# A change to a kernel

A Trainium2 kernel in raw Bass. Each change is traced through the code before it is run; then its result is given, and at the end why.

## The inputs

The reference program's inputs, by name, type and shape:

~~~text
dense_ctx: float32 [1024, 16]
ids: int32 [1024, 32]
tbl_0: float32 [125000, 32]
tbl_1: float32 [12500, 32]
tbl_2: float32 [1000, 32]
tbl_3: float32 [1000, 32]
tbl_4: float32 [1000, 32]
tbl_5: float32 [125000, 32]
tbl_6: float32 [12500, 32]
tbl_7: float32 [125000, 32]
tbl_8: float32 [1250, 32]
tbl_9: float32 [1000, 32]
tbl_10: float32 [12500, 32]
tbl_11: float32 [1250, 32]
tbl_12: float32 [1250, 32]
tbl_13: float32 [1000, 32]
tbl_14: float32 [125000, 32]
tbl_15: float32 [125000, 32]
tbl_16: float32 [1250, 32]
tbl_17: float32 [1000, 32]
tbl_18: float32 [125000, 32]
tbl_19: float32 [1000, 32]
tbl_20: float32 [12500, 32]
tbl_21: float32 [1000, 32]
tbl_22: float32 [1250, 32]
tbl_23: float32 [12500, 32]
tbl_24: float32 [1250, 32]
tbl_25: float32 [12500, 32]
tbl_26: float32 [1000, 32]
tbl_27: float32 [1250, 32]
tbl_28: float32 [125000, 32]
tbl_29: float32 [1000, 32]
tbl_30: float32 [1250, 32]
tbl_31: float32 [12500, 32]
W_top1: float32 [272, 512]
b_top1: float32 [512]
W_top2: float32 [512, 256]
b_top2: float32 [256]
W_top3: float32 [256, 1]
L0_rec_filter_0: float32 [1, 1024, 128]
L0_rec_filter_1: float32 [1, 4096, 128]
~~~

## The kernel

This version passes the check below. Parts that the changes do not touch are left out, as marked.

~~~python
from contextlib import ExitStack
import concourse.bass as bass
from concourse import mybir
F32 = mybir.dt.float32
F32R = mybir.dt.float32r
I32 = mybir.dt.int32
ALU = mybir.AluOpType
ACT = mybir.ActivationFunctionType
AX_X = mybir.AxisListType.X
P = 128
B = 1024
F = 32
D = 32
N = 128
DQ = 4
COLS = DQ * P
# ... lines 17 to 41 stand in the diff
def build_program(nc, ids, tables, w1a, w1b, w2, selectors, identity, dense, wt1, wt1d, b1, wt2, b2, wt3, out):
    with ExitStack() as ctx:
        def sb(name, shape, dt=F32):
            return ctx.enter_context(nc.sbuf_tensor(name, shape, dt))
        def sem(name):
            return ctx.enter_context(nc.semaphore(name))
        ids_all = sb("ids_all", [P, TILES, F], I32)
        ids_now = sb("ids_now", [P, 2, F], I32)
# ... lines 50 to 115 stand in the diff
        top_made, top_act, top_dve, y_out = sem("top_made"), sem("top_act"), sem("top_dve"), sem("y_out")
        block = ctx.enter_context(nc.Block())
        def has(i, inner, ahead):
            return inner or 0 <= i + ahead < BLOCKS
        def run_steps(engine, step, unroll, first, last):
            for i in range(-2, first):
                step(i, i, False)
# ... lines 123 to 129 stand in the diff
            sp.dma_start(ids_all[:], ids).then_inc(ids_in, 16)
            sp.dma_start(sel_raw, selectors).then_inc(sel_in, 16)
            sp.dma_start(ident_raw, identity).then_inc(ident_in, 16)
            sp.dma_start(w1a_raw, w1a).then_inc(w1_in, 16)
            sp.dma_start(w1b_raw, w1b).then_inc(w1_in, 16)
            sp.dma_start(w2_raw, w2).then_inc(w2_in, 16)
# ... lines 136 to 157 stand in the diff
            sp.wait_ge(y_out, 16)
        @block.gpsimd
        def _(pool):
# ... lines 161 to 165 left out
            def gather(f, parity):
                pool.indirect_dma_start(rows[:, parity, f, :], None, tables[f],
                                        bass.IndirectOffsetOnAxis(ids_now[:, parity, f:f + 1], 0)
                                        ).then_inc(gathered[parity], 16)
# ... lines 170 to 184 stand in the diff
                    t = (i - r) // PER_TILE + tile_ahead
                else:
# ... lines 187 to 206 stand in the diff
                            pool.wait_ge(cleared1, tiles + 1)
# ... lines 208 to 214 stand in the diff
            run_steps(pool, step, 16, 16, 48)
        @block.scalar
        def _(act):
            act.wait_ge(sel_in, 16)
            act.activation(sel[:], sel_raw, ACT.Copy).then_inc(sel_ready, 1)
            act.wait_ge(ident_in, 16)
            act.activation(ident[:], ident_raw, ACT.Copy).then_inc(sel_ready, 1)
            act.wait_ge(w1_summed, 1)
# ... lines 223 to 251 stand in the diff
                                act.wait_ge(gathered[tile2 % 2], 16 * F * (n_tile // 2 + 1))
                            else:
                                act.wait_ge(gathered[tile2 % 2], (i - r) * F + 16 * F * (tile2 // 2 + 1))
                            if not isinstance(i, int) or i + 2 >= 1:
                                act.wait_ge(turned, i + 2)
                            else:
                                act.wait_ge(zeros_set, 1)
                            d0 = DQ * (k2 % PER_TILE)
# ... lines 260 to 282 stand in the diff
                act.activation(h1[:, n, 0:COLS], bank[:, n, :], ACT.Relu, bias=b1_sb[:, n:n + 1]).then_inc(top_act, 1)
            for n in range(2):
                act.wait_ge(top_made, 8 + n + 1)
                act.activation(h2[:, n, 0:COLS], bank[:, n, :], ACT.Relu, bias=b2_sb[:, n:n + 1]).then_inc(top_act, 1)
# ... lines 287 to 289 left out
        def _(dve):
# ... lines 291 to 293 left out
            dve.tensor_tensor(w1a_raw, w1a_raw, w1b_raw, ALU.add).then_inc(w1_summed, 1)
            dve.wait_ge(w1_hi, 2)
            dve.wait_ge(w1_summed, 1)
            dve.tensor_tensor(w1_l[:], w1a_raw[:, 0:4, :], w1_h[:].bitcast(F32), ALU.subtract).then_inc(w1_ready, 1)
            dve.tensor_tensor(w1_e[0:32, :], w1a_raw[0:32, 4, :], w1_e[0:32, :].bitcast(F32),
# ... lines 299 to 315 stand in the diff
                for a in tiles:
                    n = 5 * (i + ahead) + a
                    dve.wait_ge(rotated, n + 1)
                    if a == 0:
                        dve.wait_ge(base_ready, i + ahead + 1)
                    g = a // 2
                    wait_count(dve, pair_used, 3 * (i + ahead - 1) + g + 1)
                    if a == 4:
                        dve.wait_ge(pair_lo_ready[0], i + ahead + 1)
# ... lines 325 to 334 stand in the diff
                                      ).then_inc(pair_lo_ready[g], 1)
# ... lines 336 to 352 stand in the diff
                else:
                    dve.wait_ge(out2_summed, i - 1)
                    dve.scalar_tensor_tensor(flat_run, source, 0.0, flat_run, ALU.max, ALU.add
# ... lines 356 to 418 stand in the diff
                dve.tensor_scalar(h1[:, n, COLS:B], bank[:, 4 + n, :], b1_sb[:, n:n + 1], 0.0,
                                  ALU.add, ALU.max).then_inc(top_dve, 1)
            for n in range(2):
                dve.wait_ge(top_made, 10 + n + 1)
                dve.tensor_scalar(h2[:, n, COLS:B], bank[:, 2 + n, :], b2_sb[:, n:n + 1], 0.0,
                                  ALU.add, ALU.max).then_inc(top_dve, 1)
            dve.wait_ge(top_made, 14)
            dve.tensor_copy(y_row[:, COLS:B], bank[0:1, 5, :]).then_inc(top_dve, 1)
# ... lines 427 to 444 stand in the diff
                pe.matmul(acc, wl, hi, start=False, stop=False)
                return pe.matmul(acc, wh, lo, start=False, stop=stop)
            def pair_products(i, inner, ahead, g):
                if not has(i, inner, ahead):
                    return
                k = i + ahead
                acc = bank[:, ACC1, :]
                if g == 0:
                    wait_count(pe, cur_ready, k)
                    if isinstance(k, int) and k == 0:
                        pe.wait_ge(w1_ready, 3)
                pe.wait_ge(pair_hi_ready, 3 * k + g + 1)
                pe.wait_ge(pair_lo_ready[g], k + 1)
                if g < 2:
                    for a in (2 * g, 2 * g + 1):
                        mm = split_product(acc, w1_h[:, a, :], w1_l[:, a, :], pair_hi[:, a, :], pair_lo[:, a, :],
                                           a == 0, False)
# ... lines 462 to 533 stand in the diff
                    acc, m = bank[:, 4 * half + n, :], slice(P * n, P * n + P)
                    pe.matmul(acc, wt1_sb[:, 0, m], feat1[:, cols], start=True, stop=False)
                    pe.matmul(acc, wt1_sb[:, 1, m], feat2[:, cols], start=False, stop=False)
                    pe.matmul(acc, wt1d_sb[:, m], dense_sb[:, cols], start=False, stop=True).then_inc(top_made, 1)
            for half, done in ((0, top_act), (1, top_dve)):
# ... lines 539 to 541 left out
                cols = slice(COLS * half, COLS * half + COLS)
                for n in range(2):
                    acc = bank[:, 2 * half + n, :]
                    for c in range(4):
                        mm = pe.matmul(acc, wt2_sb[:, c, P * n:P * n + P], h1[:, c, cols], start=(c == 0), stop=(c == 3))
                    mm.then_inc(top_made, 1)
            for half, done in ((0, top_act), (1, top_dve)):
                pe.wait_ge(done, 6)
                for c in range(2):
                    mm = pe.matmul(bank[0:1, 4 + half, :], wt3_sb[:, c:c + 1], h2[:, c, COLS * half:COLS * half + COLS],
                                   start=(c == 0), stop=(c == 1))
                mm.then_inc(top_made, 1)
def layouts():
# ... lines 555 to 563 left out
    first[:, 4], second[:, 4] = m16 * F + m16 + 16, (m16 + 16) * F + m16
    sel = np.zeros((P, N_SEL, P), np.float32)
    for half in (0, 32):
        sel[half + m, SEL_BASE, r] = 1.0
# ... lines 568 to 575 stand in the diff
    import concourse.bacc as bacc
    from concourse.bass_utils import run_bass_kernel_spmd
    first, second, sel, eye = layouts()
    f0 = np.asarray(inputs["L0_rec_filter_0"])[0]
    f1 = np.asarray(inputs["L0_rec_filter_1"])[0]
    w1a = f0[first]
    w1b = f0[second]
# ... lines 583 to 590 stand in the diff
        **{f"tbl_{f}": np.asarray(inputs[f"tbl_{f}"]) for f in range(F)},
        "w1a": w1a, "w1b": w1b, "w2": w2, "selectors": sel, "identity": eye,
        "dense": np.asarray(inputs["dense_ctx"]).T,
# ... lines 594 to 609 left out
~~~

## The check

Each version is built for the chip and then run in the instruction-level simulator with its race detector on. The run must end, and the outputs must be finite and agree with the reference within bounds. A version can fail by a data race, a semaphore race, a deadlock, NaN or inf, wrong values, a read of memory that it has not written, or a refusal by the build. The simulator fills memory that was never written with NaN and refuses most reads of bytes that still belong to an earlier tile.

## Change 1, to the kernel above

~~~diff
--- before.py
+++ after.py
@@ -17,25 +17,16 @@
 TILES = B // P
 PER_TILE = D // DQ
 BLOCKS = TILES * PER_TILE
-FT = 8
-GROUP = P // FT
-X_TILES = F // FT
-CH = 4
-UNITS = X_TILES * FT // CH
-Z_RING = 4
+GROUP = 4
+GROUPS = F // GROUP // 2
+SLOTS = 2 * DQ
 DENSE = 16
 H1, H2 = 512, 256
-LAYER2_SPLIT = "PDPFPDPF"
-SUM1_AT = 4
-GATHER_AT = (2, 2, 6, 6)
+SUM1_AT, CUR_LOW_AT = 6, 5
+GATHER_AT = (1, 3, 5, 7)
 PAIR_SPLIT = "DP"
-SEL_BASE, SEL_ROT, SEL_REP = 0, 1, 6
-N_SEL = SEL_REP + X_TILES
-SPREAD = (16 * 2 * (CH - 1), 16 * 2 * CH)
-SPLIT_UNITS = [s for s in range(UNITS) if LAYER2_SPLIT[s] != "F"]
-F_UNITS = [s for s in range(UNITS) if LAYER2_SPLIT[s] == "F"]
-def rank(s, kinds):
-    return sum(LAYER2_SPLIT[t] in kinds for t in range(s))
+SEL_BASE, SEL_ROT = 0, 1
+N_SEL = 6
 def wait_count(engine, semaphore, count):
     if not (isinstance(count, int) and count <= 0):
         engine.wait_ge(semaphore, count)
@@ -50,66 +41,72 @@
         rows = sb("rows", [P, 2, F, D])
         split_rows = sb("split_rows", [P, DQ, P], F32R)
         x_pair = sb("x_pair", [P, COLS], F32R)
-        x_rep = sb("x_rep", [P, 2, COLS], F32R)
+        x_rows = sb("x_rows", [P, 4, F, DQ])
         base = sb("base", [P, COLS])
         pair_z = sb("pair_z", [P, 4, COLS])
         pair_hi = sb("pair_hi", [P, 4, COLS], F32R)
         pair_lo = sb("pair_lo", [P, 4, COLS], F32R)
         last_hl = sb("last_hl", [P, COLS], F32R)
-        cur_rep = sb("cur_rep", [P, 2, FT, COLS])
-        z = sb("z", [P, Z_RING, CH, COLS])
-        z_h = sb("z_h", [P, Z_RING - 1, CH, COLS], F32R)
-        z_l = sb("z_l", [P, Z_RING - 1, CH, COLS], F32R)
+        cur = sb("cur", [P, 2, COLS])
+        cur_h = sb("cur_h", [P, 2, DQ, P], F32R)
+        cur_l = sb("cur_l", [P, 2, DQ, P], F32R)
+        work = sb("work", [P, 7 * B])
+        scaled_sum = sb("scaled_sum", [P, 2, COLS])
+        halves = sb("halves", [P, DQ, 2, N])
+        out2 = sb("out2", [P, DQ, N])
         run1 = sb("run1", [P, DQ, P])
         run2 = sb("run2", [P, DQ, P])
+        feat2_rows = sb("feat2_rows", [P, TILES, N])
         feat1 = sb("feat1", [P, B])
         feat2 = sb("feat2", [P, B])
         w1_h = sb("w1_h", [P, 4, N], F32R)
         w1_l = sb("w1_l", [P, 4, N], F32R)
         w1_e = sb("w1_e", [P, N], F32R)
-        w2_h = sb("w2_h", [P, len(SPLIT_UNITS), CH, N], F32R)
-        w2_l = sb("w2_l", [P, len(SPLIT_UNITS), CH, N], F32R)
-        w2_f = sb("w2_f", [P, max(1, len(F_UNITS)), CH, N])
+        w2_h = sb("w2_h", [P, F, N], F32R)
+        w2_l = sb("w2_l", [P, F, N], F32R)
         sel = sb("sel", [P, N_SEL, P], F32R)
         ident = sb("ident", [P, P], F32R)
         b1_sb = sb("b1_sb", [P, H1 // P])
         b2_sb = sb("b2_sb", [P, H2 // P])
         wt3_sb = sb("wt3_sb", [P, H2 // P])
-        flat = z[:, :, :, :].rearrange("p a c q -> p (a c q)")
-        n2, ns, n1 = UNITS * CH * N, N_SEL * P, 5 * N
-        w2_raw = flat[:, 0:n2].rearrange("p (c n) -> p c n", n=N)
-        sel_raw = flat[:, n2:n2 + ns].rearrange("p (c n) -> p c n", n=P)
-        w1a_raw = flat[:, n2 + ns:n2 + ns + n1].rearrange("p (c n) -> p c n", n=N)
-        w1b_raw = flat[:, n2 + ns + n1:n2 + ns + 2 * n1].rearrange("p (c n) -> p c n", n=N)
-        ident_raw = flat[:, n2 + ns + 2 * n1:n2 + ns + 2 * n1 + P]
-        h1 = flat[:, 0:4 * B].rearrange("p (c b) -> p c b", c=4)
-        h2 = flat[:, 4 * B:6 * B].rearrange("p (c b) -> p c b", c=2)
-        y_row = flat[0:1, 6 * B:7 * B]
-        crf = cur_rep[:, :, :, :].rearrange("p a c q -> p (a c q)")
-        wt1_sb = crf[:, 0:1024].rearrange("p (c n) -> p c n", c=2)
-        wt1d_sb = crf[0:DENSE, 1024:1536]
-        dense_sb = crf[0:DENSE, 1536:2560]
-        wt2_sb = crf[:, 2560:3584].rearrange("p (c n) -> p c n", c=4)
+        wt1_sb = sb("wt1_sb", [P, 2, H1])
+        wt1d_sb = sb("wt1d_sb", [DENSE, H1])
+        dense_sb = sb("dense_sb", [DENSE, B])
+        wt2_sb = sb("wt2_sb", [P, 4, H2])
+        ns, n1 = N_SEL * P, 5 * N
+        w2_raw = work[:, 0:F * N].rearrange("p (c n) -> p c n", n=N)
+        at = F * N
+        sel_raw = work[:, at:at + ns].rearrange("p (c n) -> p c n", n=P)
+        w1a_raw = work[:, at + ns:at + ns + n1].rearrange("p (c n) -> p c n", n=N)
+        w1b_raw = work[:, at + ns + n1:at + ns + 2 * n1].rearrange("p (c n) -> p c n", n=N)
+        ident_raw = work[:, at + ns + 2 * n1:at + ns + 2 * n1 + P]
+        scaled = work[:, 0:4 * B].rearrange("p (a g n) -> p a g n", a=2, g=GROUPS)
+        chain = work[:, 4 * B:6 * B].rearrange("p (d j n) -> p d j n", d=DQ, j=GROUP)
+        partial = work[:, 6 * B:7 * B].rearrange("p (a n) -> p a n", a=2)
+        h1 = work[:, 0:4 * B].rearrange("p (c b) -> p c b", c=4)
+        h2 = work[:, 4 * B:6 * B].rearrange("p (c b) -> p c b", c=2)
+        y_row = work[0:1, 6 * B:7 * B]
         bank = ctx.enter_context(nc.psum_tensor("bank", [P, 8, COLS], F32))
-        ACC2, ACC1, TURN, REP, ROT = 0, 2, 3, 4, 6
+        U_SCALED, U_CHAINED, ACC1, TURN, ROT = 0, 2, 4, 5, 6
         ids_in = sem("ids_in")
         w1_in, w2_in, sel_in, ident_in = sem("w1_in"), sem("w2_in"), sem("sel_in"), sem("ident_in")
         zeros_set = sem("zeros_set")
         sel_ready, w1_summed, w1_hi, w1_ready = sem("sel_ready"), sem("w1_summed"), sem("w1_hi"), sem("w1_ready")
-        w2_hi, w2_lo, w2_plain = sem("w2_hi"), sem("w2_lo"), sem("w2_plain")
+        w2_hi, w2_lo = sem("w2_hi"), sem("w2_lo")
         ids_copied = sem("ids_copied")
         gathered = [sem("gathered_even"), sem("gathered_odd")]
         staged_hi, staged_lo = sem("staged_hi"), sem("staged_lo")
-        turned, x_pair_ready, x_rep_ready = sem("turned"), sem("x_pair_ready"), sem("x_rep_ready")
+        turned, x_pair_ready, x_rows_ready = sem("turned"), sem("x_pair_ready"), sem("x_rows_ready")
         base_made, base_ready = sem("base_made"), sem("base_ready")
         rotated, paired = sem("rotated"), sem("paired")
         pair_hi_ready = sem("pair_hi_ready")
         pair_lo_ready = [sem("pair_lo0_ready"), sem("pair_lo1_ready"), sem("pair_lo2_ready")]
         pair_used = sem("pair_used")
-        cur_ready, cur_summed, cur_spread = sem("cur_ready"), sem("cur_summed"), [sem("cur_spread_low"), sem("cur_spread_high")]
-        repeated, z_ready, z_hi_ready = sem("repeated"), sem("z_ready"), sem("z_hi_ready")
-        lo_by_dve, lo_by_pool = sem("lo_by_dve"), sem("lo_by_pool")
-        z_used, out2_summed = sem("z_used"), sem("out2_summed")
+        cur_ready, cur_hi_ready, cur_lo_ready, cur_summed = sem("cur_ready"), sem("cur_hi_ready"), sem("cur_lo_ready"), sem("cur_summed")
+        u_scaled_made, u_chained_made = sem("u_scaled_made"), sem("u_chained_made")
+        group_scaled, partial_made, scaled_summed = sem("group_scaled"), sem("partial_made"), sem("scaled_summed")
+        chained, chains_halved, out2_made, out2_summed = sem("chained"), sem("chains_halved"), sem("out2_made"), sem("out2_summed")
+        rows_turned, feat2_ready = sem("rows_turned"), sem("feat2_ready")
         folded1, folded2 = sem("folded1"), sem("folded2")
         halved1, halved2, cleared1 = sem("halved1"), sem("halved2"), sem("cleared1")
         top_in, bias_in = sem("top_in"), sem("bias_in")
@@ -123,7 +120,7 @@
             with engine.Fori(first // unroll, last // unroll) as q:
                 for r in range(unroll):
                     step(q * unroll + r, r, True)
-            for i in range(last, BLOCKS):
+            for i in range(last, BLOCKS + 1):
                 step(i, i, False)
         @block.sync
         def _(sp):
@@ -136,22 +133,10 @@
             sp.dma_start(b1_sb[:], b1).then_inc(bias_in, 16)
             sp.dma_start(b2_sb[:], b2).then_inc(bias_in, 16)
             sp.dma_start(wt3_sb[:], wt3).then_inc(bias_in, 16)
-            def spread(k, parity):
-                sp.wait_ge(cur_ready, k + 1)
-                for c in range(1, FT):
-                    n = P - GROUP * c
-                    sp.dma_start(cur_rep[0:n, parity, c, :], cur_rep[GROUP * c:P, parity, 0, :]).then_inc(cur_spread[c // CH], 16)
-                    sp.dma_start(cur_rep[n:P, parity, c, :], cur_rep[0:GROUP * c, parity, 0, :]).then_inc(cur_spread[c // CH], 16)
-            for k in range(4):
-                spread(k, k % 2)
-            with sp.Fori(2, BLOCKS // 2) as q:
-                for r in range(2):
-                    spread(q * 2 + r, r)
-            sp.wait_ge(z_ready, UNITS * BLOCKS)
-            sp.dma_start(wt1_sb, wt1).then_inc(top_in, 16)
-            sp.dma_start(wt1d_sb, wt1d).then_inc(top_in, 16)
-            sp.dma_start(dense_sb, dense).then_inc(top_in, 16)
-            sp.dma_start(wt2_sb, wt2).then_inc(top_in, 16)
+            sp.dma_start(wt1_sb[:], wt1).then_inc(top_in, 16)
+            sp.dma_start(wt1d_sb[:], wt1d).then_inc(top_in, 16)
+            sp.dma_start(dense_sb[:], dense).then_inc(top_in, 16)
+            sp.dma_start(wt2_sb[:], wt2).then_inc(top_in, 16)
             sp.wait_ge(top_act, 2 * 3 + 1)
             sp.wait_ge(top_dve, 2 * 3 + 1)
             sp.dma_start(out, y_row).then_inc(y_out, 16)
@@ -170,15 +155,24 @@
             take_ids(0, 0)
             for f in range(F):
                 gather(f, 0)
-            def pair_low(i, inner, g):
-                if PAIR_SPLIT[g] == "P" and has(i, inner, 1):
-                    pool.wait_ge(pair_hi_ready, 3 * (i + 1) + g + 1)
+            def pair_low(i, inner, g, ahead):
+                if PAIR_SPLIT[g] == "P" and has(i, inner, ahead):
+                    pool.wait_ge(pair_hi_ready, 3 * (i + ahead) + g + 1)
                     pool.tensor_tensor(pair_lo[:, 2 * g:2 * g + 2, :], pair_z[:, 2 * g:2 * g + 2, :],
                                        pair_hi[:, 2 * g:2 * g + 2, :].bitcast(F32), ALU.subtract
                                        ).then_inc(pair_lo_ready[g], 1)
+            def sum_scaled(k, d):
+                n = DQ * k + d
+                pool.wait_ge(group_scaled, GROUPS * (n + 1))
+                wait_count(pool, scaled_summed, n)
+                pool.tensor_tensor(partial, scaled[:, d % 2, 0:2, :], scaled[:, d % 2, 2:4, :], ALU.add
+                                   ).then_inc(partial_made, 1)
+                wait_count(pool, chained, 4 * GROUPS * (n - 2) + GROUP)
+                pool.wait_ge(partial_made, n + 1)
+                pool.tensor_tensor(scaled_sum[:, d % 2, :], partial[:, 0, :], partial[:, 1, :], ALU.add
+                                   ).then_inc(scaled_summed, 1)
             def step(i, r, inner):
                 tile_ahead = (r + 10) // PER_TILE
-                t = i + (PER_TILE * tile_ahead - r) if isinstance(i, int) else None
                 parity, group = tile_ahead % 2, (r + 2) % PER_TILE
                 fetch = inner or tile_ahead < TILES
                 if inner:
@@ -187,20 +181,27 @@
                     t = tile_ahead
                 if fetch and group == 0:
                     wait_count(pool, staged_lo, PER_TILE * (t - 1))
+                    wait_count(pool, x_rows_ready, PER_TILE * (t - 1))
                     wait_count(pool, gathered[parity], 16 * F * (t // 2) if isinstance(t, int)
                                else 8 * F * (t - parity))
                     pool.wait_ge(ids_in, 16)
                     take_ids(t, parity)
-                pair_low(i, inner, 0)
-                for s in range(UNITS):
-                    if LAYER2_SPLIT[s] == "P" and has(i, inner, 0):
-                        n_hi = rank(UNITS, "PD") * i + rank(s, "PD") + 1
-                        pool.wait_ge(z_hi_ready, n_hi)
-                        pool.tensor_tensor(z_l[:, s % Z_RING], z[:, s % Z_RING],
-                                           z_h[:, s % Z_RING].bitcast(F32), ALU.subtract
-                                           ).then_inc(lo_by_pool, 1)
+                for s in range(SLOTS):
+                    if s % 2 == 0 and s >= 2 and has(i, inner, 0):
+                        sum_scaled(i, s // 2 - 1)
                     if s == 0:
-                        pair_low(i, inner, 1)
+                        if has(i, inner, -1):
+                            sum_scaled(i - 1, DQ - 1)
+                    if s == 2:
+                        pair_low(i, inner, 1, 1)
+                    if s == 7:
+                        pair_low(i, inner, 0, 2)
+                    if s == CUR_LOW_AT and has(i, inner, 1):
+                        pool.wait_ge(cur_hi_ready, i + 2)
+                        wait_count(pool, u_chained_made, 4 * GROUPS * i)
+                        pool.tensor_tensor(cur_l[:, 1 - r % 2].rearrange("p d b -> p (d b)"), cur[:, 1 - r % 2],
+                                           cur_h[:, 1 - r % 2].rearrange("p d b -> p (d b)").bitcast(F32), ALU.subtract
+                                           ).then_inc(cur_lo_ready, 1)
                     if s == SUM1_AT and has(i, inner, 1):
                         if (r + 1) % PER_TILE == 0:
                             tiles = (i - r) // PER_TILE + (r + 1) // PER_TILE if inner else (i + 1) // PER_TILE
@@ -208,7 +209,7 @@
                         wait_count(pool, cur_summed, i + 1)
                         pool.wait_ge(cur_ready, i + 2)
                         run = run1[:].rearrange("p d b -> p (d b)")
-                        pool.tensor_tensor(run, run, cur_rep[:, 1 - r % 2, 0, :], ALU.add).then_inc(cur_summed, 1)
+                        pool.tensor_tensor(run, run, cur[:, 1 - r % 2], ALU.add).then_inc(cur_summed, 1)
                     for n in range(4):
                         if GATHER_AT[n] == s and fetch:
                             gather(4 * group + n, parity)
@@ -223,29 +224,41 @@
             act.activation(w1_h[:], w1a_raw[:, 0:4, :], ACT.Copy).then_inc(w1_hi, 1)
             act.activation(w1_e[:], w1a_raw[:, 4, :], ACT.Copy).then_inc(w1_hi, 1)
             act.wait_ge(w2_in, 16)
-            for n, s in enumerate(SPLIT_UNITS):
-                act.activation(w2_h[:, n], w2_raw[:, CH * s:CH * s + CH, :], ACT.Copy).then_inc(w2_hi, 1)
-            def pair_high(i, inner, g):
-                if has(i, inner, 1):
-                    n = 3 * (i + 1) + g
+            for n in range(2):
+                act.activation(w2_h[:, 16 * n:16 * n + 16, :], w2_raw[:, 16 * n:16 * n + 16, :], ACT.Copy).then_inc(w2_hi, 1)
+            def pair_high(i, inner, g, ahead=1):
+                if has(i, inner, ahead):
                     if g < 2:
-                        act.wait_ge(paired, 5 * (i + 1) + 2 * g + 2)
+                        act.wait_ge(paired, 5 * (i + ahead) + 2 * g + 2)
                         act.activation(pair_hi[:, 2 * g:2 * g + 2, :], pair_z[:, 2 * g:2 * g + 2, :],
                                        ACT.Copy).then_inc(pair_hi_ready, 1)
                     else:
                         act.wait_ge(paired, 5 * (i + 1) + 5)
                         act.activation(last_hl[:], pair_z[:, 0, :], ACT.Copy).then_inc(pair_hi_ready, 1)
+            def scale_groups(i, r, inner, s):
+                if not has(i, inner, 0):
+                    return
+                d = s // 2
+                n = DQ * i + d
+                if s == 0 and isinstance(i, int) and i == 0:
+                    act.wait_ge(w2_lo, 2)
+                    act.wait_ge(w1_ready, 3)
+                if s % 2 == 0:
+                    wait_count(act, partial_made, n - 1)
+                if s == 0:
+                    act.wait_ge(x_rows_ready, i + 1)
+                for g in (2 * (s % 2), 2 * (s % 2) + 1):
+                    act.wait_ge(u_scaled_made, GROUPS * n + g + 1)
+                    for j in range(GROUP):
+                        f = GROUP * g + j
+                        mul = act.activation(scaled[:, d % 2, g, N * j:N * j + N], bank[:, U_SCALED + g % 2, N * j:N * j + N],
+                                             ACT.Copy, scale=x_rows[:, r % 4, f, d:d + 1])
+                    mul.then_inc(group_scaled, 1)
             def step(i, r, inner):
                 k2, tile2 = r + 2, (r + 2) // PER_TILE
-                pair_high(i, inner, 0)
-                for s in range(UNITS):
-                    if LAYER2_SPLIT[s] != "F" and has(i, inner, 0):
-                        act.wait_ge(z_ready, UNITS * i + s + 1)
-                        act.activation(z_h[:, s % Z_RING], z[:, s % Z_RING], ACT.Copy).then_inc(z_hi_ready, 1)
+                for s in range(SLOTS):
+                    scale_groups(i, r, inner, s)
                     if s == 0:
-                        pair_high(i, inner, 1)
-                    if s == 1:
-                        pair_high(i, inner, 2)
                         if has(i, inner, 2):
                             n_tile = (i + 2 - (r + 2) % PER_TILE) // PER_TILE if isinstance(i, int) else None
                             if n_tile is not None:
@@ -260,23 +273,35 @@
                             act.activation(split_rows[:, :, 0:F],
                                            rows[:, tile2 % 2, :, d0:d0 + DQ].rearrange("p f d -> p d f"),
                                            ACT.Copy).then_inc(staged_hi, 1)
-                    if s == 3 and has(i, inner, 1):
-                        act.wait_ge(pair_used, 3 * (i + 1) + 3)
-                        wait_count(act, cur_summed, i)
-                        wait_count(act, z_ready, UNITS * i)
-                        act.activation(cur_rep[:, 1 - r % 2, 0, :], bank[:, ACC1, :], ACT.Relu).then_inc(cur_ready, 1)
+                            wait_count(act, chained, 4 * GROUPS * DQ * (i - 1))
+                            act.activation(x_rows[:, k2 % 4, :, :], rows[:, tile2 % 2, :, d0:d0 + DQ],
+                                           ACT.Copy).then_inc(x_rows_ready, 1)
+                    if s == 1:
+                        pair_high(i, inner, 1)
+                    if s == 2:
+                        pair_high(i, inner, 2)
                     if s == 3 and has(i, inner, 2):
                         act.wait_ge(turned, i + 3)
                         act.activation(x_pair[:], bank[:, TURN, :], ACT.Copy).then_inc(x_pair_ready, 1)
+                    if s == 4 and has(i, inner, 1):
+                        act.wait_ge(pair_used, 3 * (i + 1) + 3)
+                        wait_count(act, cur_summed, i)
+                        wait_count(act, u_chained_made, 4 * GROUPS * i)
+                        wait_count(act, cur_lo_ready, i)
+                        act.activation(cur[:, 1 - r % 2, :], bank[:, ACC1, :], ACT.Relu).then_inc(cur_ready, 1)
+                        act.activation(cur_h[:, 1 - r % 2].rearrange("p d b -> p (d b)"), bank[:, ACC1, :],
+                                       ACT.Relu).then_inc(cur_hi_ready, 1)
                     if s == 4 and has(i, inner, 2):
                         act.wait_ge(base_made, i + 3)
                         wait_count(act, paired, 5 * (i + 2))
                         act.activation(base[:], bank[:, TURN, :], ACT.Copy).then_inc(base_ready, 1)
-                if has(i, inner, 2):
-                    wait_count(act, repeated, X_TILES * (i + 1))
-                    act.wait_ge(x_pair_ready, i + 3)
-                    act.activation(x_rep[:, r % 2, :], x_pair[:].bitcast(F32), ACT.Copy).then_inc(x_rep_ready, 1)
+                    if s == 6:
+                        pair_high(i, inner, 0, 2)
             run_steps(act, step, 16, 16, 48)
+            act.wait_ge(rows_turned, 1)
+            act.activation(feat2[:, 0:COLS], bank[:, ROT, :], ACT.Copy).then_inc(feat2_ready, 1)
+            act.wait_ge(rows_turned, 2)
+            act.activation(feat2[:, COLS:B], bank[:, ROT + 1, :], ACT.Copy).then_inc(feat2_ready, 1)
             act.wait_ge(bias_in, 48)
             for n in range(4):
                 act.wait_ge(top_made, n + 1)
@@ -299,17 +324,10 @@
                               ALU.subtract).then_inc(w1_ready, 1)
             dve.wait_ge(w1_ready, 2)
             dve.tensor_copy(w1_e[0:16, :], w1a_raw[0:16, 4, :]).then_inc(w1_ready, 1)
-            for n, s in enumerate(SPLIT_UNITS):
+            for n in range(2):
                 dve.wait_ge(w2_hi, n + 1)
-                dve.tensor_tensor(w2_l[:, n], w2_raw[:, CH * s:CH * s + CH, :], w2_h[:, n].bitcast(F32),
-                                  ALU.subtract).then_inc(w2_lo, 1)
-            for n, s in enumerate(F_UNITS):
-                dve.tensor_copy(w2_f[:, n], w2_raw[:, CH * s:CH * s + CH, :]).then_inc(w2_plain, 1)
-            dve.wait_ge(w1_ready, 3)
-            dve.wait_ge(sel_ready, 2)
-            dve.wait_ge(w2_lo, len(SPLIT_UNITS))
-            if F_UNITS:
-                dve.wait_ge(w2_plain, len(F_UNITS))
+                dve.tensor_tensor(w2_l[:, 16 * n:16 * n + 16, :], w2_raw[:, 16 * n:16 * n + 16, :],
+                                  w2_h[:, 16 * n:16 * n + 16, :].bitcast(F32), ALU.subtract).then_inc(w2_lo, 1)
             def pair_mul(i, inner, ahead, tiles, r):
                 if not has(i, inner, ahead):
                     return
@@ -325,10 +343,10 @@
                     if a == 0:
                         wait_count(dve, pair_lo_ready[2], i + ahead)
                     dve.tensor_tensor(pair_z[:, a % 4, :], bank[:, ROT + (r + ahead + a) % 2, :], base[:], ALU.mult).then_inc(paired, 1)
-            def pair_low(i, inner, g):
-                if g < 2 and PAIR_SPLIT[g] != "D" or not has(i, inner, 1):
+            def pair_low(i, inner, g, ahead=1):
+                if g < 2 and PAIR_SPLIT[g] != "D" or not has(i, inner, ahead):
                     return
-                dve.wait_ge(pair_hi_ready, 3 * (i + 1) + g + 1)
+                dve.wait_ge(pair_hi_ready, 3 * (i + ahead) + g + 1)
                 if g < 2:
                     dve.tensor_tensor(pair_lo[:, 2 * g:2 * g + 2, :], pair_z[:, 2 * g:2 * g + 2, :],
                                       pair_hi[:, 2 * g:2 * g + 2, :].bitcast(F32), ALU.subtract
@@ -336,17 +354,41 @@
                 else:
                     dve.tensor_tensor(last_hl[32:64, :], pair_z[32:64, 0, :], last_hl[32:64, :].bitcast(F32),
                                       ALU.subtract).then_inc(pair_lo_ready[2], 1)
-            def low(i, s):
-                if LAYER2_SPLIT[s] == "D":
-                    dve.wait_ge(z_hi_ready, rank(UNITS, "PD") * i + rank(s, "PD") + 1)
-                    dve.tensor_tensor(z_l[:, s % Z_RING], z[:, s % Z_RING], z_h[:, s % Z_RING].bitcast(F32),
-                                      ALU.subtract).then_inc(lo_by_dve, 1)
+            def chain_group(i, r, inner, d, g):
+                block_of, slot = (i, r) if d < 2 else (i - 1, r - 1)
+                n = DQ * block_of + d
+                m = 4 * GROUPS * n + GROUP * g
+                if g == 0:
+                    dve.wait_ge(scaled_summed, n + 1)
+                    if d == 0:
+                        wait_count(dve, chains_halved, block_of)
+                    if isinstance(n, int) and n == 0:
+                        dve.wait_ge(w2_lo, 2)
+                        dve.wait_ge(x_rows_ready, 1)
+                dve.wait_ge(u_chained_made, GROUPS * n + g + 1)
+                for j in range(GROUP):
+                    if g:
+                        dve.wait_ge(chained, m + j - 3)
+                    before = chain[:, d, j, :] if g else scaled_sum[:, d % 2, N * j:N * j + N]
+                    dve.scalar_tensor_tensor(chain[:, d, j, :], bank[:, U_CHAINED + g % 2, N * j:N * j + N],
+                                             x_rows[:, slot % 4, GROUP * (GROUPS + g) + j, d:d + 1], before,
+                                             ALU.mult, ALU.add).then_inc(chained, 1)
+            def halve_chains(i, inner):
+                if has(i, inner, -1):
+                    dve.wait_ge(chained, 4 * GROUPS * DQ * i)
+                    wait_count(dve, out2_made, i - 1)
+                    dve.tensor_tensor(halves[:], chain[:, :, 0:2, :], chain[:, :, 2:4, :], ALU.add).then_inc(chains_halved, 1)
+            def join_chains(i, inner):
+                if has(i, inner, -1):
+                    dve.wait_ge(chains_halved, i)
+                    wait_count(dve, out2_summed, i - 1)
+                    dve.tensor_tensor(out2[:], halves[:, :, 0, :], halves[:, :, 1, :], ALU.add).then_inc(out2_made, 1)
             def sum_layer2(i, r, inner):
                 if not has(i, inner, -1):
                     return
                 flat_run = run2[:].rearrange("p d b -> p (d b)")
-                source = bank[:, ACC2 + (r - 1) % 2, :]
-                dve.wait_ge(z_used, UNITS * i)
+                source = out2[:].rearrange("p d b -> p (d b)")
+                dve.wait_ge(out2_made, i)
                 if (r - 1) % PER_TILE == 0:
                     wait_count(dve, folded2, tiles_before(i, r, inner, -1))
                     dve.tensor_scalar(flat_run, source, 0.0, None, ALU.max).then_inc(out2_summed, 1)
@@ -356,63 +398,59 @@
                                              ).then_inc(out2_summed, 1)
                 if (r - 1) % PER_TILE == PER_TILE - 1:
                     dve.wait_ge(out2_summed, i)
-                    fold(i, r, inner, -1, run2, feat2, halved2, folded2)
+                    t = tiles_before(i, r, inner, -1)
+                    rows_of = feat2_rows[:, t, :] if isinstance(t, int) else feat2_rows[:, bass.ds(t, 1), :].rearrange("p a n -> p (a n)")
+                    fold(t, rows_of, run2, halved2, folded2)
             def fold_layer1(i, r, inner):
                 if has(i, inner, 1) and (r + 1) % PER_TILE == PER_TILE - 1:
                     dve.wait_ge(cur_summed, i + 2)
-                    fold(i, r, inner, 1, run1, feat1, halved1, folded1)
+                    t = tiles_before(i, r, inner, 1)
+                    cols = bass.ds((i - r) * (P // PER_TILE) + P * ((r + 1) // PER_TILE), P) if inner \
+                        else slice(P * t, P * t + P)
+                    fold(t, feat1[:, cols], run1, halved1, folded1)
                     dve.wait_ge(folded1, tiles_before(i, r, inner, 1) + 1)
                     dve.memset(run1[:], 0.0).then_inc(cleared1, 1)
             def tiles_before(i, r, inner, ahead):
                 return (i - r) // PER_TILE + (r + ahead) // PER_TILE if inner else (i + ahead) // PER_TILE
-            def fold(i, r, inner, ahead, run, feat, halved, folded):
-                t = tiles_before(i, r, inner, ahead)
-                cols = bass.ds((i - r) * (P // PER_TILE) + P * ((r + ahead) // PER_TILE), P) if inner \
-                    else slice(P * t, P * t + P)
+            def fold(t, features, run, halved, folded):
                 dve.tensor_tensor(run[:, 0:2, :], run[:, 0:2, :], run[:, 2:4, :], ALU.add).then_inc(halved, 1)
                 dve.wait_ge(halved, t + 1)
-                dve.tensor_tensor(feat[:, cols], run[:, 0, :], run[:, 1, :], ALU.add).then_inc(folded, 1)
+                dve.tensor_tensor(features, run[:, 0, :], run[:, 1, :], ALU.add).then_inc(folded, 1)
             def step(i, r, inner):
-                for s in range(UNITS):
-                    if has(i, inner, 0):
-                        n = UNITS * i + s
-                        if s % 2 == 0:
-                            dve.wait_ge(repeated, X_TILES * i + s // 2 + 1)
-                        wait_count(dve, z_used, n - Z_RING + 1)
-                        half = s % 2
-                        if s < 2:
-                            dve.wait_ge(cur_spread[half], SPREAD[half] * (i + 1))
-                        dve.tensor_tensor(z[:, s % Z_RING],
-                                          bank[:, REP + s // 2 % 2, :].unsqueeze(1).to_broadcast([P, CH, COLS]),
-                                          cur_rep[:, r % 2, CH * half:CH * half + CH, :], ALU.mult).then_inc(z_ready, 1)
-                        if s:
-                            low(i, s - 1)
+                for s in range(SLOTS):
+                    if s == 4:
+                        halve_chains(i, inner)
+                    d = (s // 2 + 2) % DQ
+                    if has(i, inner, 0 if s >= 4 else -1):
+                        for g in (2 * (s % 2), 2 * (s % 2) + 1):
+                            chain_group(i, r, inner, d, g)
+                            if s == 4 and g == 0:
+                                join_chains(i, inner)
+                    elif s == 4:
+                        join_chains(i, inner)
                     if s == 0:
-                        if has(i, inner, -1):
-                            low(i - 1, UNITS - 1)
                         pair_mul(i, inner, 1, (2, 3), r)
-                        pair_low(i, inner, 0)
+                    if s == 1 and has(i, inner, 2):
+                        dve.wait_ge(staged_hi, i + 3)
+                        k2 = r + 2
+                        d0 = DQ * (k2 % PER_TILE)
+                        dve.tensor_tensor(split_rows[:, :, F:2 * F],
+                                          rows[:, (k2 // PER_TILE) % 2, :, d0:d0 + DQ].rearrange("p f d -> p d f"),
+                                          split_rows[:, :, 0:F].bitcast(F32), ALU.subtract).then_inc(staged_lo, 1)
                     if s == 1:
-                        pair_mul(i, inner, 1, (4,), r)
                         pair_low(i, inner, 1)
                     if s == 2:
+                        pair_mul(i, inner, 1, (4,), r)
+                    if s == 3:
                         pair_low(i, inner, 2)
-                        if has(i, inner, 2):
-                            dve.wait_ge(staged_hi, i + 3)
-                            k2 = r + 2
-                            d0 = DQ * (k2 % PER_TILE)
-                            dve.tensor_tensor(split_rows[:, :, F:2 * F],
-                                              rows[:, (k2 // PER_TILE) % 2, :, d0:d0 + DQ].rearrange("p f d -> p d f"),
-                                              split_rows[:, :, 0:F].bitcast(F32), ALU.subtract).then_inc(staged_lo, 1)
-                    if s == 3:
+                    if s == 4:
                         sum_layer2(i, r, inner)
-                    if s == 6:
+                    if s == 5:
+                        pair_mul(i, inner, 2, (0, 1), r)
+                    if s == 7:
+                        pair_low(i, inner, 0, 2)
                         fold_layer1(i, r, inner)
-                    if s == UNITS - 1:
-                        pair_mul(i, inner, 2, (0, 1), r)
             run_steps(dve, step, 16, 16, 48)
-            low(BLOCKS - 1, UNITS - 1)
-            sum_layer2(BLOCKS, BLOCKS, False)
             dve.wait_ge(bias_in, 48)
             for n in range(4):
                 dve.wait_ge(top_made, 4 + n + 1)
@@ -427,18 +465,11 @@
         @block.tensor
         def _(pe):
             pe.wait_ge(sel_ready, 2)
-            def repeat_fields(i, inner, ahead, t, parity):
+            def rotate(i, inner, ahead, tiles, parity):
                 if has(i, inner, ahead):
-                    if t == 0:
-                        pe.wait_ge(x_rep_ready, i + ahead + 1)
-                    wait_count(pe, z_ready, UNITS * (i + ahead) + 2 * (t - 1))
-                    pe.matmul(bank[:, REP + t % 2, :], sel[:, SEL_REP + t, :], x_rep[:, parity, :],
-                              start=True, stop=True).then_inc(repeated, 1)
-            def rotate(i, inner, tiles, parity):
-                if has(i, inner, 2):
                     for a in tiles:
-                        wait_count(pe, paired, 5 * (i + 2) + a - 1)
-                        pe.matmul(bank[:, ROT + (parity + a) % 2, :], sel[:, SEL_ROT + a, :], x_pair[:],
+                        wait_count(pe, paired, 5 * (i + ahead) + a - 1)
+                        pe.matmul(bank[:, ROT + (parity + ahead + a) % 2, :], sel[:, SEL_ROT + a, :], x_pair[:],
                                   start=True, stop=True).then_inc(rotated, 1)
             def split_product(acc, wh, wl, hi, lo, start, stop):
                 pe.matmul(acc, wh, hi, start=start, stop=False)
@@ -462,72 +493,67 @@
                 else:
                     mm = pe.matmul(acc, w1_e[:], last_hl[:], start=False, stop=True)
                 mm.then_inc(pair_used, 1)
-            def unit_products(i, s, parity, between):
-                acc = bank[:, ACC2 + parity, :]
-                if s == 0:
-                    wait_count(pe, out2_summed, i - 1)
-                    if isinstance(i, int) and i == 0:
-                        pe.wait_ge(w2_lo, len(SPLIT_UNITS))
-                        if F_UNITS:
-                            pe.wait_ge(w2_plain, len(F_UNITS))
-                kind = LAYER2_SPLIT[s]
-                if kind == "F":
-                    pe.wait_ge(z_ready, UNITS * i + s + 1)
-                elif kind == "D":
-                    pe.wait_ge(lo_by_dve, rank(UNITS, "D") * i + rank(s, "D") + 1)
-                else:
-                    pe.wait_ge(lo_by_pool, rank(UNITS, "P") * i + rank(s, "P") + 1)
-                for c in range(CH):
-                    if c == 2:
-                        between()
-                    start, stop = s == 0 and c == 0, s == UNITS - 1 and c == CH - 1
-                    if kind == "F":
-                        mm = pe.matmul(acc, w2_f[:, F_UNITS.index(s), c, :], z[:, s % Z_RING, c, :],
-                                       start=start, stop=stop)
-                    else:
-                        n = SPLIT_UNITS.index(s)
-                        mm = split_product(acc, w2_h[:, n, c, :], w2_l[:, n, c, :], z_h[:, s % Z_RING, c, :],
-                                           z_l[:, s % Z_RING, c, :], start, stop)
-                mm.then_inc(z_used, 1)
+            def group_products(acc, fields, d, parity):
+                return split_product(acc, cur_h[:, parity, d, :], cur_l[:, parity, d, :],
+                                     w2_h[:, fields:fields + GROUP, :], w2_l[:, fields:fields + GROUP, :], True, True)
+            def scaled_group(i, inner, d, g, parity):
+                if has(i, inner, 0):
+                    n = GROUPS * (DQ * i + d) + g
+                    if d == 0 and g == 0:
+                        pe.wait_ge(cur_lo_ready, i + 1)
+                        if isinstance(i, int) and i == 0:
+                            pe.wait_ge(w2_lo, 2)
+                    wait_count(pe, group_scaled, n - 1)
+                    group_products(bank[:, U_SCALED + g % 2, :], GROUP * g, d, parity).then_inc(u_scaled_made, 1)
+            def chained_group(i, inner, d, g, parity):
+                ahead = 0 if d < 2 else -1
+                if has(i, inner, ahead):
+                    n = GROUPS * (DQ * (i + ahead) + d) + g
+                    wait_count(pe, chained, GROUP * (n - 1))
+                    group_products(bank[:, U_CHAINED + g % 2, :], GROUP * (GROUPS + g), d,
+                                   (parity + ahead) % 2).then_inc(u_chained_made, 1)
             def step(i, r, inner):
                 parity = r % 2
-                for s in range(UNITS):
-                    if s == 1 and has(i, inner, 2):
+                for s in range(SLOTS):
+                    if s == 3 and has(i, inner, 2):
                         pe.wait_ge(staged_lo, i + 3)
                         wait_count(pe, base_ready, i + 2)
                         for d in range(DQ):
                             mm = pe.matmul(bank[:, TURN, P * d:P * d + P], split_rows[:, d, :], ident[:],
                                            start=True, stop=True)
                         mm.then_inc(turned, 1)
-                    if s % 2 == 0 and s // 2 + 2 < X_TILES:
-                        repeat_fields(i, inner, 0, s // 2 + 2, parity)
-                    elif s % 2 == 0:
-                        repeat_fields(i, inner, 1, s // 2 + 2 - X_TILES, 1 - parity)
-                    if s == 2 and has(i, inner, 2):
+                    g = 2 * (s % 2)
+                    scaled_group(i, inner, s // 2, g, parity)
+                    chained_group(i, inner, (s // 2 + 2) % DQ, g, parity)
+                    if s == 0:
+                        pair_products(i, inner, 1, 0)
+                    if s == 1:
+                        rotate(i, inner, 1, (4,), parity)
+                    if s == 3:
+                        pair_products(i, inner, 1, 1)
+                    if s == 4:
+                        pair_products(i, inner, 1, 2)
+                    if s == 5:
+                        rotate(i, inner, 2, (0, 1), parity)
+                    if s == 7:
+                        rotate(i, inner, 2, (2, 3), parity)
+                    scaled_group(i, inner, s // 2, g + 1, parity)
+                    chained_group(i, inner, (s // 2 + 2) % DQ, g + 1, parity)
+                    if s == 4 and has(i, inner, 2):
                         pe.wait_ge(x_pair_ready, i + 3)
                         pe.matmul(bank[:, TURN, :], sel[:, SEL_BASE, :], x_pair[:], start=True, stop=True
                                   ).then_inc(base_made, 1)
-                    if s == 4:
-                        rotate(i, inner, (0, 1), parity)
-                    def between():
-                        if s == 5:
-                            rotate(i, inner, (2, 3), parity)
-                        if s == 6:
-                            rotate(i, inner, (4,), parity)
-                    if has(i, inner, 0):
-                        unit_products(i, s, parity, between)
-                    else:
-                        between()
-                    if s == 0:
-                        pair_products(i, inner, 1, 1)
-                        pair_products(i, inner, 1, 2)
-                    if s == 7:
-                        pair_products(i, inner, 2, 0)
             run_steps(pe, step, 2, 2, BLOCKS - 2)
+            for half in range(2):
+                pe.wait_ge(folded2, 4 * half + 4)
+                for t in range(4):
+                    mm = pe.matmul(bank[:, ROT + half, P * t:P * t + P], feat2_rows[:, 4 * half + t, :], ident[:].bitcast(F32),
+                                   start=True, stop=True)
+                mm.then_inc(rows_turned, 1)
             pe.wait_ge(top_in, 64)
             pe.wait_ge(bias_in, 48)
             pe.wait_ge(folded1, TILES)
-            pe.wait_ge(folded2, TILES)
+            pe.wait_ge(feat2_ready, 2)
             for half in range(2):
                 cols = slice(COLS * half, COLS * half + COLS)
                 for n in range(4):
@@ -568,8 +594,6 @@
         for a in range(4):
             sel[half + (m + 4 * a + kk) % F, SEL_ROT + a, r] = 1.0
         sel[half + (m + 16) % F, SEL_ROT + 4, r] = 1.0
-        for t in range(X_TILES):
-            sel[half + FT * t + r // GROUP, SEL_REP + t, r] = 1.0
     return first, second, sel, np.eye(P, dtype=np.float32)
 def kernel(**inputs):
     import numpy as np
@@ -583,8 +607,7 @@
     w1b[:F, 0] = 0
     w1a[48:, 4] = 0
     w1b[48:, 4] = 0
-    by_group = f1.reshape(X_TILES, FT, FT, GROUP, N).transpose(1, 3, 0, 2, 4)
-    w2 = np.stack([np.roll(by_group[h], -h, axis=2) for h in range(FT)]).reshape(P, UNITS * CH, N)
+    w2 = f1.reshape(F, N, N).transpose(1, 0, 2)
     wt1 = np.asarray(inputs["W_top1"])
     arrays = {
         "ids": np.asarray(inputs["ids"]).reshape(TILES, P, F).transpose(1, 0, 2),
~~~

### Trace

1. Hunks in order.
- Constants: GROUP=4, GROUPS=32//4//2=4, SLOTS=8, SUM1_AT=6, CUR_LOW_AT=5, N_SEL=6.
- Buffers: x_rep, cur_rep, z, z_h and z_l go; x_rows, cur, cur_h, cur_l, work, scaled_sum, halves, out2 and feat2_rows come. Top weights get own tensors. PSUM banks: U_SCALED 0-1, U_CHAINED 2-3, ACC1 4, TURN 5, ROT 6-7. New semaphores.
- run_steps gains trip i=64. SP loses the spread loop.
- Pool: sum_scaled, cur_l, an x_rows_ready wait.
- ACT: w2_h in two parts, scale_groups, x_rows, a second ACC1 read into cur_h, feat2 copies.
- DVE: w2_l, chain_group, halve, join, feat2_rows.
- PE: rotate gains `ahead`; group_products; row turning.
- Host: w2 layout, selectors.

2. Is `work` large enough? It has 7168 words. Raw loads end at 4096+768+640+640+128=6272. `scaled` is 0..4096, `chain` 4096..6144, `partial` 6144..7168. Total SBUF is roughly 170 KiB of about 208, far from the limit.

3. May the new data overwrite raw weights still being read? `scaled` covers w2_raw: at i=0 ACT does `act.wait_ge(w2_lo, 2)` and `act.wait_ge(w1_ready, 3)`. `partial` covers ident_raw and `chain` covers sel_raw and w1a/w1b; both follow group_scaled, which follows those waits, and PE's `sel_ready, 2` precedes u_scaled_made. The DVE waits that were removed are thus met through ACT.

4. Scaled path, n=4i+d. PE group index m waits `group_scaled, m-1`: group m-2, last user of that bank, is done. ACT waits u_scaled_made 4n+g+1. Only the fourth activation increments; the ScalarE queue is strict FIFO and all four write disjoint columns, with no read among them. `scaled[:, d % 2]` was read for n-2, and the wait is partial_made n-1: exact. Pool waits group_scaled 4(n+1), scaled_summed n for `partial`, and partial_made n+1 before reading it back.
scaled_sum slot d%2 was read by group 0 of n-2, the chained count 16(n-2)+4: matches the wait. For n=0,1 it is negative and skipped.

5. Chained path. m=16n+4g; for g>0 the predecessor (g-1,j) has index m-4+j, so count m+j-3: the wait written. PE waits `chained, 4*(n-1)` for the bank of group n-2: exact. At d=0, chains_halved equals block_of before `chain` is overwritten; d=1..3 come later on the same queue. halve waits chained 64i, all of block i-1; halves are guarded by out2_made i-1, out2 by out2_summed i-1.

6. x_rows ring of 4. Step i writes block i+2 over block i-2. ACT waits `chained` 64(i-1), which covers blocks 0..i-2. At inner r=0, slot -1 % 4 = 3, and 16q-1 modulo 4 is 3. DVE's read is covered because scaled_summed follows group_scaled, which follows ACT's x_rows_ready i+1. Rows: t=2 is fetched from i=6 after staged_lo and x_rows_ready reach 8, so tile 0 is free.

7. ACC1 now has two readers. cur_ready is incremented by the first; cur_hi_ready by the second. Of these two, pair_products g=0 for k=i+1 waits only `cur_ready, k`. Can it start over ACC1 while cur_h is still being read? In PE's step i, slot 0, `scaled_group(i, inner, s // 2, g, parity)` precedes it and waits cur_lo_ready i+1. Pool's cur_l for block i waited cur_hi_ready i+1. So the second read is over. For k=0 there is no earlier reader. At i=0, k=1, cur_lo_ready 1 applies. This is closed, though by a wait made for another purpose.

8. cur, cur_h and cur_l slots. Writing block i+1 replaces block i-1: cur_summed i, cur_lo_ready i, u_chained_made 16i. The last chained group of block i-1 is at PE step i, slot 3, after all its scaled groups. Pool's cur_l has the same 16i wait.

9. Pairs. rotated/paired order is (0,1) at step k-2 slot 5, (2,3) at k-1 slot 0, 4 at slot 2. PE issues 0,1 at slot 5, 2,3 at slot 7, 4 at slot 1. rotate's bank (parity+ahead+a)%2 equals DVE's (r+ahead+a)%2. pair_high for g=0 moves to slot 6 with ahead 2, pair_low g=0 to slot 7; pair_high's count uses 5(i+ahead), pair_low's 3(i+ahead). a=0 waits pair_lo_ready[2] i+2, met at slot 3. x_pair is rewritten after turned i+3, which PE issues at slot 3 after rotate 4 at slot 1; matmuls complete in program order.

10. Is there a cycle? Middle step i. ACT slot 4's cur needs PE's slot 4 pair product, which needs DVE slot 3 last_hl, from ACT slot 2, from DVE slot 2 pair_mul 4, from PE slot 1 rotate, from DVE slot 0 muls. Pool slot 2 sum_scaled(i,0) needs ACT slots 0-1 and DVE slot 0; DVE slot 0 needs Pool slot 6 of the step before. DVE slot 2 (d=3) needs Pool slot 0, needing ACT slot 7 before. DVE slot 4 needs Pool slot 2. ACT slot 2's partial_made 4i comes from Pool slot 0; slot 4 from Pool slot 2. base at ACT slot 4 needs PE slot 4's end, itself needing ACT slot 3 groups. DVE slot 7's fold needs Pool slot 6, which needs ACT slot 5 and DVE slot 4. Every edge goes backward.

11. First and last trips. i=-2: only ahead-2 work has a block; x_rows block 0 has no positive wait. i=64: Pool does sum_scaled(63,3); DVE chains d=2,3, halves, joins through `elif s == 4`, sums, folds t=7. PE's chained_group with ahead -1 runs. Nothing fetches, since 74//8=9.

12. Values. f1 as (f, h, n) transposed gives w2[h, f, n]; cur_h[h, b] stationary gives [b, (f n)], scaled by x_rows[b, f, d]. Fields 0-15 are summed by Pool, 16-31 by the chain, which starts from scaled_sum; four j lanes are joined. relu and the sum over d follow. Row turning multiplies feat2_rows[b, n] with the identity, giving [n, b].

13. Tail. rows_turned writes banks 6 and 7: DVE's last reads precede pair_hi for block 63, which PE awaited. PE waits feat2_ready 2 before banks 0-7; folded2=8 implies all chained reads. h1, h2 and y_row follow top_made.

14. Operands: scalar_tensor_tensor takes one PSUM tensor; Pool touches only SBUF. The Trainium skill bars GpSimd from PSUM and a second PSUM input on VectorE; neither occurs. The matmul moving operand is [P,4,128] against a 512-column bank: 512 elements, one bank. Whether the builder wants equal ranks is not shown. All shapes elsewhere agree.

15. Weighing: no fault stands. The riskiest new access is the second read of ACC1 for cur_h, ordered by `pe.wait_ge(cur_lo_ready, i + 1)` ahead of pair_products. The remaining doubt is builder acceptance of the 3-D moving operand and an unseen line. The forecast is a pass.

Verdict before the run: it passes the check (chance of passing: 82 in 100).

### Result

The version passed the check.

## Why change 1 passed

A near version deadlocked:

~~~text
DeadlockException: Deadlock detected!
simulate(): machine quiescent with 18 timeline(s) still parked — deadlock:
  core 0 I-20301: parked on SemWait { wait: SyncWait { sync_type: semaphore, id: 124, ant_name: Some("pair_hi_ready"), wait_mode: sem_ge_imm, wait_value: Some(6), wait_reg: None }, receive_overhead_ns: 12 }
  core 0 I-210: parked on SemWait { wait: SyncWait { sync_type: semaphore, id: 135, ant_name: Some("group_scaled"), wait_mode: sem_ge_imm, wait_value: Some(4), wait_reg: None }, receive_overhead_ns: 35 }
[cut]
~~~

From that version to this one (the hunks that bear on the fault; 10 others are left out):

~~~diff
--- before.py
+++ after.py
@@ -256,11 +257,7 @@
             def step(i, r, inner):
                 k2, tile2 = r + 2, (r + 2) // PER_TILE
-                pair_high(i, inner, 0)
                 for s in range(SLOTS):
                     scale_groups(i, r, inner, s)
                     if s == 0:
-                        pair_high(i, inner, 1)
-                    if s == 1:
-                        pair_high(i, inner, 2)
                         if has(i, inner, 2):
                             n_tile = (i + 2 - (r + 2) % PER_TILE) // PER_TILE if isinstance(i, int) else None
@@ -280,5 +277,12 @@
                             act.activation(x_rows[:, k2 % 4, :, :], rows[:, tile2 % 2, :, d0:d0 + DQ],
                                            ACT.Copy).then_inc(x_rows_ready, 1)
-                    if s == 3 and has(i, inner, 1):
+                    if s == 1:
+                        pair_high(i, inner, 1)
+                    if s == 2:
+                        pair_high(i, inner, 2)
+                    if s == 3 and has(i, inner, 2):
+                        act.wait_ge(turned, i + 3)
+                        act.activation(x_pair[:], bank[:, TURN, :], ACT.Copy).then_inc(x_pair_ready, 1)
+                    if s == 4 and has(i, inner, 1):
                         act.wait_ge(pair_used, 3 * (i + 1) + 3)
                         wait_count(act, cur_summed, i)
@@ -519,24 +523,25 @@
                                            start=True, stop=True)
                         mm.then_inc(turned, 1)
-                    if s == 2 and has(i, inner, 2):
+                    g = 2 * (s % 2)
+                    scaled_group(i, inner, s // 2, g, parity)
+                    chained_group(i, inner, (s // 2 + 2) % DQ, g, parity)
+                    if s == 0:
+                        pair_products(i, inner, 1, 0)
+                    if s == 1:
+                        rotate(i, inner, 1, (4,), parity)
+                    if s == 3:
+                        pair_products(i, inner, 1, 1)
+                    if s == 4:
+                        pair_products(i, inner, 1, 2)
+                    if s == 5:
+                        rotate(i, inner, 2, (0, 1), parity)
+                    if s == 7:
+                        rotate(i, inner, 2, (2, 3), parity)
+                    scaled_group(i, inner, s // 2, g + 1, parity)
+                    chained_group(i, inner, (s // 2 + 2) % DQ, g + 1, parity)
+                    if s == 4 and has(i, inner, 2):
                         pe.wait_ge(x_pair_ready, i + 3)
                         pe.matmul(bank[:, TURN, :], sel[:, SEL_BASE, :], x_pair[:], start=True, stop=True
                                   ).then_inc(base_made, 1)
-                    if s == 4:
-                        rotate(i, inner, (0, 1), parity)
-                    g = 2 * (s % 2)
-                    scaled_group(i, inner, s // 2, g, parity)
-                    chained_group(i, inner, (s // 2 + 2) % DQ, g, parity)
-                    if s == 5:
-                        rotate(i, inner, (2, 3), parity)
-                    if s == 6:
-                        rotate(i, inner, (4,), parity)
-                    scaled_group(i, inner, s // 2, g + 1, parity)
-                    chained_group(i, inner, (s // 2 + 2) % DQ, g + 1, parity)
-                    if s == 0:
-                        pair_products(i, inner, 1, 1)
-                        pair_products(i, inner, 1, 2)
-                    if s == 7:
-                        pair_products(i, inner, 2, 0)
             run_steps(pe, step, 2, 2, BLOCKS - 2)
             for half in range(2):
~~~

The riskiest point is the placement of block i+1's pair work among PE's scaled groups, because each engine runs its stream in order.

Near version, step 0. PE's slot 0 issues scaled groups 0 and 1, then calls `pair_products(i, inner, 1, 2)`, which waits `pair_hi_ready` for 3*1+2+1 = 6. ACT gives the sixth increment in `pair_high(i, inner, 2)` at slot 1, behind `scale_groups(i, r, inner, s)`. That call waits `u_scaled_made` 3, and group 2 is issued only in PE's slot 1. So `pair_hi_ready` stays at 5 and `group_scaled` at 2, and Pool's first `sum_scaled` waits for 4. Both message values, 6 and 4, fit. I-20301 is likely PE, or DVE's `pair_low`, which asks for the same 6; I-210 is likely Pool.

The passing version calls `pair_products(i, inner, 1, 2)` under PE's `if s == 4:`, and ACT does its part under `if s == 2:`. PE has then issued the groups ACT needs.

The older kernel also placed the product in slot 0. There ACT waited on DVE's `z_ready`, whose slot-1 wait on `z_used`, 8i-2, asks only for earlier blocks.

The rule comes from the code: no wait may need an increment queued behind itself.

The trace in hindsight. The forecast was right. Step 10 decided it: it placed PE's product at slot 4 behind "DVE slot 3 last_hl, from ACT slot 2", which is the order the near version lacks. It did not say which order would have deadlocked.



The result settles step 14's doubt about operand rank: the build accepted the [P,4,128] moving operand against a 512-column bank. Step 4 lets one increment on the fourth activation stand for all four, from a page that calls the ScalarE queue strict FIFO; the simulator accepted it, and a chip run is not run. Step 13 leaned on left-out lines for ACT's half of `y_row`, whose write is not printed.

To carry over. When pair work is moved among the slots of an engine that also feeds a two-bank ring, check at step 0 that each wait's increment is not queued, on the other engine, behind a wait for something this engine issues later.
